# A change to a kernel

A Trainium2 kernel in raw Bass. Each change is traced through the code before it is run; then its result is given, and at the end why.

## The inputs

From the reference program:

~~~python
kernel_name = 'mk_cond_seq_d2_seqx_r4_13ce27'
~~~

The reference program's inputs, by name, type and shape:

~~~text
x: float32 [16, 256, 256]
cond_1024: float32 [16, 256]
mask_BxSxSx11_ik0: int32 [16, 256, 256, 11]
L0_cond_W_self: float32 [256, 512]
L0_cond_b_self: float32 [256]
L0_cond_w_bias: float32 [11]
L0_cond_b_bias: float32 []
L0_cond_Wq: float32 [2, 256, 256]
L0_cond_bq: float32 [2, 256]
L0_cond_Wk: float32 [2, 256, 256]
L0_cond_bk: float32 [2, 256]
L0_cond_Wout: float32 [2, 16, 16, 256]
L0_cond_bout: float32 [2, 256]
L1_cond_mat_qkv_w: float32 [768, 256]
L1_cond_q_bias: float32 [256]
L1_cond_v_bias: float32 [256]
L1_cond_scale_mul: float32 [1, 16, 1, 1]
L1_cond_proj_w: float32 [256, 256]
L1_cond_proj_b: float32 [256]
L1_cond_ada_w: float32 [1536, 256]
L1_cond_ada_b: float32 [1536]
L1_cond_fc1_w: float32 [1024, 256]
L1_cond_fc1_b: float32 [1024]
L1_cond_fc2_w: float32 [256, 1024]
L1_cond_fc2_b: float32 [256]
~~~

## The kernel

This version passes the check below. Parts that the changes do not touch are left out, as marked.

~~~python
from contextlib import ExitStack
import concourse.bass as bass
from concourse import mybir
from concourse.alu_op_type import AluOpType as ALU
F32 = mybir.dt.float32
BF16 = mybir.dt.bfloat16
F32R = mybir.dt.float32r
I32 = mybir.dt.int32
ACT = mybir.ActivationFunctionType
AX_X = mybir.AxisListType.X
P = 128
B, N, F = 16, 256, 256
T = N // P
C2 = F // P
H, HD = 16, 16
HT = P // HD
M, L = 20, 11
G4 = 4 * M
DFF = 1024
# ... lines 20 to 24 left out
SLOT = 16
NSLOT = 6
KROWS = NSLOT * SLOT
HH = T * 2 * H
# ... lines 29 to 31 left out
def ge(eng, sem, value):
    if not isinstance(value, int) or value > 0:
        eng.wait_ge(sem, value)
def turns(turn, eng, stages, first=0, last=B):
    def peeled(i):
        turn(*(i - back if 0 <= i - back < B else None for back in range(stages)), i % 2)
    for i in range(first, 5):
        peeled(i)
    with eng.Fori(0, (B - 6) // 2) as i:
        turn(*(i * 2 + 5 - back for back in range(stages)), 1)
        turn(*(i * 2 + 6 - back for back in range(stages)), 0)
    for i in range(B - 1, last):
        peeled(i)
# ... lines 45 to 48 left out
def build(nc, t):
    with ExitStack() as top:
        def alloc(scope, name, shape, dt=F32):
            return scope.enter_context(nc.sbuf_tensor(name, shape, dt))
        def sems(scope, *names):
            return [scope.enter_context(nc.semaphore(n)) for n in names]
        ps = top.enter_context(nc.psum_tensor("ps", [P, 8, 512], F32))
        x_res = alloc(top, "x_res", [P, B * T, F])
        ident = alloc(top, "ident", [P, P])
        ident_b = alloc(top, "ident_b", [P, P], BF16)
        ones = alloc(top, "ones", [P, P])
        neg_half = alloc(top, "neg_half", [P, 2 * T])
        ln_eps = alloc(top, "ln_eps", [P, 2 * T])
        zero = alloc(top, "zero", [P, 1])
# ... lines 63 to 70 stand in the diff
        b_proj = alloc(top, "b_proj", [P, C2])
        b_fc1 = alloc(top, "b_fc1", [P, DFF // P])
        b_fc2 = alloc(top, "b_fc2", [P, C2])
        head_scale = alloc(top, "head_scale", [P, H])
# ... lines 75 to 99 stand in the diff
            w_x = alloc(graph, "w_x", [P, C2, F])
            w_q = alloc(graph, "w_q", [P, 2, C2, F])
# ... lines 102 to 265 left out
            g = dict(
                x_res=x_res, ident=ident, ones=ones, head_of_row=head_of_row, w_x=w_x, w_q=w_q, b_self=b_self, b_q=b_q,
                b_out_sum=b_out_sum, w_label=w_label, b_label=b_label, q_cond=q_cond, k_all=k_all, v_all=v_all, xT=xT, adj=adj, ada=ada,
                w_ada=w_ada, b_ada=b_ada, silu=silu, ada_in=ada_in, xT_in=xT_in, adj_in=adj_in, ident_b=ident_b, ones_b=ones_b,
                neg_half=neg_half, ln_eps=ln_eps, w_qkv=w_qkv, w_proj=w_proj, bias_qk=bias_qk, b_v=b_v, b_proj=b_proj,
                head_scale=head_scale, late_weights=late_weights, LATE=LATE, place_offset=place_offset, stats=stats,
# ... lines 272 to 282 stand in the diff
    x_in = alloc(scope, "x_in", [P, 2, T, F])
    weighted = alloc(scope, "weighted", [P, E2 * L])
# ... lines 285 to 301 left out
def norm_stats(nc, x_res, b, stats, stats_made):
    for tt in range(T):
        nc.vector.bn_stats(stats[:, tt, :], x_res[:, bass.ds(b * T + tt, 1), :].rearrange("p a f -> p (a f)")).then_inc(stats_made, 1)
def norm_moments(nc, stats, mean_var, mv_made):
    for tt in range(T):
        nc.vector.bn_aggr(mean_var[:, tt, :], stats[:, tt, :]).then_inc(mv_made, 1)
def norm_root(pool, nc, b, mean_var, g, var_eps, rstd, mv_made, eps_made, rstd_made):
    pool.wait_ge(mv_made, T * (b + 1))
# ... lines 310 to 316 stand in the diff
    xT, adj, xT_in, adj_in = g["xT"], g["adj"], g["xT_in"], g["adj_in"]
    ada, w_ada, b_ada, silu, ada_in = g["ada"], g["w_ada"], g["b_ada"], g["silu"], g["ada_in"]
    (x_in, weighted, count, no_edge, label_bias, edge_bias, nz, cond, qT, k_blocks, v_masked, v_blocks, scores, row_max, total, inverse, weightT, mixT) = graph_buffers
    ident_b, ones_b = g["ident_b"], g["ones_b"]
    w_qkv, w_proj, bias_qk = g["w_qkv"], g["w_proj"], g["bias_qk"]
    b_v, b_proj, head_scale = g["b_v"], g["b_proj"], g["head_scale"]
    place_offset, row_head, rest, parts = g["place_offset"], g["row_head"], g["rest"], g["parts"]
    stats, mean_var, var_eps, rstd, x_hat, x1T = g["stats"], g["mean_var"], g["var_eps"], g["rstd"], g["x_hat"], g["x1T"]
    qk, squares, sum_sq, minus_half, root = g["qk"], g["squares"], g["sum_sq"], g["minus_half"], g["root"]
    root_sq, root_err, three_halves = g["root_sq"], g["root_err"], g["three_halves"]
    qkn = squares
    x_arrived = sems(scope, "x_in_arrived_even", "x_in_arrived_odd")
    (sums_mm, nz_made, cond_made, feat_mm, feat_out, q_mm, q_out, kb_made, vm_made, vt_mm,
     vb_made, cnt_made, lab_w, lab_made, neg_made, edge_made, aff_mm, aff_out, edge_max, shifted, weight_exp,
     sum_made, rec_made, norm_made, wT_mm, wT_out, mix_mm, mixT_made, out_mm, x_made, ada_mm, ada_out) = sems(
        scope, "sums_mm", "nz_made_g", "cond_made", "feat_mm", "feat_out", "q_mm", "q_out",
        "kb_made", "vm_made", "vt_mm", "vb_made", "cnt_made", "lab_w", "lab_made", "neg_made", "edge_made",
        "aff_mm", "aff_out", "edge_max", "shifted", "weight_exp", "sum_made", "rec_made", "norm_made", "wT_mm", "wT_out",
# ... lines 335 to 354 stand in the diff
     res_mm, res_made, ones_set, key_ones_in, gated_bias, seeded, pairs_made, blocks_made) = sems(
        scope, "stats_made", "mv_made", "eps_made", "rstd_made", "xhat_made", "xt_mm", "x1_out", "qk_mm", "qk_out", "v_mm",
        "v_out", "sq_made", "ss_made", "root_step", "qkn_made", "qkt_mm", "high_made", "rest_made", "mid_made", "low_made",
        "parts_out", "stack_in", "s_mm", "max_made_a", "m_mm", "m_out", "m_low_in", "m_high_in", "st_mm", "exp_made_a",
        "pv_mm_a", "os_out", "otok_mm", "den_made", "otok_made", "ot_mm", "ot_out", "proj_mm", "proj_out", "res_mm",
# ... lines 360 to 365 stand in the diff
    SLOTS = 10
    GROUPS = 8
    GROUPS_AT = ((), (0,), (1,), (2,), (3,), (4,), (5,), (6,), (7,), ())
    VALUES = (3, 4, 6, 9)
    QK_BANK, PV_BANK, SIDE, COLS = 2, 0, 5, 6
# ... lines 371 to 377 left out
    def _(sp):
# ... lines 379 to 421 left out
        sp.dma_start(x_in[:, 1], t["x"][(B - 1) * N:B * N, :].rearrange("(t p) f -> p t f", p=P)).then_inc(x_arrived[1], 16)
        put_part(0, 0, 0, high_made)
        put_part(0, 0, 1, mid_made)
# ... lines 425 to 431 stand in the diff
        def shift(b, par, d):
            pool.wait_ge(edge_max, 2 * b + d + 1)
            nc.gpsimd.tensor_tensor(scores[:, par, d], scores[:, par, d], row_max[:, d].unsqueeze(3).broadcast_to([P, T, H, M]),
                                    ALU.subtract).then_inc(shifted, 1)
        def normalise(b, par, d):
            pool.wait_ge(rec_made, 2 * b + d + 1)
            nc.gpsimd.tensor_tensor(scores[:, par, d], scores[:, par, d], inverse[:, d].unsqueeze(3).broadcast_to([P, T, H, M]),
                                    ALU.mult).then_inc(norm_made, 1)
# ... lines 440 to 481 left out
        def blocks_of_pairs(f, par):
# ... lines 483 to 493 left out
            for k in range(C2):
                nc.gpsimd.tensor_tensor(key_blocks[:, par, k], key_sums[:, k * KP:(k + 1) * KP].unsqueeze(1).broadcast_to([P, HT, KP]),
                                        row_head[:].unsqueeze(2).broadcast_to([P, HT, KP]), ALU.mult).then_inc(blocks_made, 1)
        def turn(f, b, c, d, par):
# ... lines 498 to 500 left out
            if f is not None:
                roots(f)
# ... lines 503 to 508 stand in the diff
        normalise(B - 1, 1, 0)
        normalise(B - 1, 1, 1)
        roots(0)
        pool.wait_ge(x_made, B)
        nc.gpsimd.memset(v_ones[:, :, :, :, HD:2 * HD], 1.0).then_inc(ones_set, 1)
# ... lines 514 to 520 stand in the diff
            act.wait_ge(shifted, 2 * b + d + 1)
# ... lines 522 to 557 left out
        def shift_scale(n, par, bank=SIDE):
            act.wait_ge(xt_mm, n + 1)
            ge(act, v_mm, n - 1)
            for k in range(C2):
                nc.scalar.activation(x1T[:, par, k, :], halves(ps, bank)[:, k, :], ACT.Identity,
                                     bias=ada[:, 4 * C2 + k, bass.ds(n, 1)],
                                     scale=ada[:, 2 * C2 + k, bass.ds(n, 1)]).then_inc(x1_out, 1)
# ... lines 565 to 589 left out
        def add_bias_v(d):
            act.wait_ge(ot_mm, d + 1)
            ge(act, proj_mm, d)
            for k in range(C2):
                nc.scalar.activation(oT[:, k, :], halves(ps, SIDE)[:, k, :], ACT.Identity, bias=b_v[:, k:k + 1]).then_inc(ot_out, 1)
        def gate(d):
            act.wait_ge(proj_mm, d + 1)
            ge(act, res_mm, d)
            if isinstance(d, int):
                ge(act, gated_bias, C2)
            for k in range(C2):
                nc.scalar.activation(projT[:, k, :], halves(ps, SIDE)[:, k, :], ACT.Identity, bias=b_gated[:, k, bass.ds(d, 1)],
                                     scale=ada[:, k, bass.ds(d, 1)]).then_inc(proj_out, 1)
# ... lines 603 to 612 left out
        def turn(f, b, c, d, par):
            for s in range(SLOTS):
# ... lines 615 to 618 left out
                if following(f) is not None and s == 4:
# ... lines 620 to 625 stand in the diff
                    add_bias_v(d)
# ... lines 627 to 632 left out
                if f is not None and s == 6:
                    high(f, par)
                if f is not None and s == 7:
# ... lines 636 to 641 stand in the diff
        exponentials(B - 1, 1, 0)
# ... lines 643 to 648 left out
        shift_scale(1, 1)
# ... lines 650 to 656 stand in the diff
            dve.wait_ge(x_made, n + 1)
            norm_stats(nc, x_res, n, stats, stats_made)
            dve.wait_ge(stats_made, T * (n + 1))
            norm_moments(nc, stats, mean_var, mv_made)
        def normalise(n):
            dve.wait_ge(rstd_made, n + 1)
            ge(dve, xt_mm, n)
            for tt in range(T):
                nc.vector.tensor_scalar(x_hat[:, tt, :], x_res[:, bass.ds(n * T + tt, 1), :].rearrange("p a f -> p (a f)"),
                                        mean_var[:, tt, 0:1], rstd[:, tt:tt + 1], ALU.subtract, ALU.mult).then_inc(xhat_made, 1)
# ... lines 667 to 777 left out
        def maxima(b, n):
# ... lines 779 to 781 left out
            dve.wait_ge(s_mm, GROUPS * b + n + 1)
# ... lines 783 to 785 left out
        def rests(f, par):
            for w in range(2):
# ... lines 788 to 796 stand in the diff
            for tt in range(T):
                nc.vector.tensor_tensor(o_tok[:, tt, :].rearrange("p (c h d) -> p h c d", c=C2, d=HD),
                                        places[:, tt, :, 0:HD].rearrange("p (h c) d -> p h c d", c=C2),
                                        denom[:, tt, :].rearrange("p (h c) -> p h c", c=C2).unsqueeze(3).broadcast_to([P, HT, C2, HD]),
                                        ALU.mult).then_inc(otok_made, 1)
        def residual(d):
            dve.wait_ge(res_mm, d + 1)
            x = x_res[:, bass.ds(d * T, T), :].rearrange("p t f -> p (t f)")
            nc.vector.tensor_tensor(x, ps[:, SIDE, :], x, ALU.add).then_inc(res_made, 1)
        def turn(f, b, c, d, par):
            ahead = following(f)
            for s in range(SLOTS):
# ... lines 809 to 828 left out
                if f is not None and s == 6:
# ... lines 830 to 835 stand in the diff
        take_qk(0, 0)
# ... lines 837 to 849 left out
        dve.wait_ge(g["late_weights"], g["LATE"])
# ... lines 851 to 857 stand in the diff
            pe.wait_ge(q_out, 4 * b + 2 * d + 2)
# ... lines 859 to 961 left out
        def norm_transposed(n, bank=SIDE):
            pe.wait_ge(xhat_made, T * (n + 1))
            ge(pe, v_out, n - 1)
            for tt in range(T):
                for k in range(C2):
                    mm = nc.tensor.transpose(halves(ps, bank)[:, k, tt * P:(tt + 1) * P], x_hat[:, tt, k * P:(k + 1) * P], ident[:])
            mm.then_inc(xt_mm, 1)
# ... lines 969 to 1027 left out
        def values(c, par, hg):
# ... lines 1029 to 1032 left out
            pe.wait_ge(exp_made, 8 * c + 2 * hg + 2)
            for kt in range(T):
                for j in range(4):
                    place = 4 * hg + j
                    mm = nc.tensor.matmul(halves(ps, PV_BANK)[32 * j:32 * j + 32, hg % 2, :],
                                          v_ones[:, par, kt, HT * (place % 2) + place // 2, :],
# ... lines 1039 to 1055 stand in the diff
            pe.wait_ge(v_out, min(d + 3, B) if isinstance(d, int) else d + 3)
# ... lines 1057 to 1064 left out
        def project(d):
            pe.wait_ge(ot_out, C2 * (d + 1))
            for m in range(C2):
                for k in range(C2):
                    mm = nc.tensor.matmul(halves(ps, SIDE)[:, m, :], w_proj[:, k, m * P:(m + 1) * P], oT[:, k, :],
                                          start=(k == 0), stop=(k == C2 - 1))
            mm.then_inc(proj_mm, 1)
        def residual(d):
            pe.wait_ge(proj_out, C2 * (d + 1))
            for tt in range(T):
                for k in range(C2):
                    mm = nc.tensor.transpose(ps[:, SIDE, (C2 * tt + k) * P:(C2 * tt + k + 1) * P], projT[:, k, tt * P:(tt + 1) * P],
                                             ident[:])
            mm.then_inc(res_mm, 1)
        def turn(f, b, c, d, par):
            for s in range(SLOTS):
# ... lines 1081 to 1102 left out
                if c is not None and s in VALUES:
# ... lines 1104 to 1109 stand in the diff
        weights_of(B - 2, 0, 0)
        pe.wait_ge(x_made, B - 2)
        raw_scores(B - 1, 1, 1)
        pe.wait_ge(g["late_weights"], g["LATE"])
# ... lines 1114 to 1124 left out
        weights_of(B - 1, 1, 1)
# ... lines 1126 to 1386 stand in the diff
           L0_cond_bq, L0_cond_Wk, L0_cond_bk, L0_cond_Wout, L0_cond_bout, L1_cond_mat_qkv_w, L1_cond_q_bias,
# ... lines 1388 to 1420 left out
~~~

## The check

Each version is built for the chip and then run in the instruction-level simulator with its race detector on. The run must end, and the outputs must be finite and agree with the reference within bounds. A version can fail by a data race, a semaphore race, a deadlock, NaN or inf, wrong values, a read of memory that it has not written, or a refusal by the build. The simulator fills memory that was never written with NaN and refuses most reads of bytes that still belong to an earlier tile.

## Change 1, to the kernel above

~~~diff
--- before.py
+++ after.py
@@ -63,8 +63,11 @@
         head_of_row = alloc(top, "head_of_row", [P, HT])
         w_qkv = alloc(top, "w_qkv", [P, C2, 3 * F])
         w_proj = alloc(top, "w_proj", [P, C2, F])
-        w_fc1 = alloc(top, "w_fc1", [P, C2, DFF])
-        w_fc2 = alloc(top, "w_fc2", [P, DFF // P, F])
+        with ExitStack() as loaded:
+            w_fc1 = alloc(loaded, "w_fc1", [P, C2, DFF])
+            w_fc2 = alloc(loaded, "w_fc2", [P, DFF // P, F])
+        w1_low = alloc(top, "w1_low", [P, C2 * DFF], F32R)
+        w2_low = alloc(top, "w2_low", [P, DFF * C2], F32R)
         ada = alloc(top, "ada", [P, 6 * C2, B])
         bias_qk = alloc(top, "bias_qk", [P, 2 * F])
         b_v = alloc(top, "b_v", [P, C2])
@@ -75,25 +78,26 @@
         place_offset = alloc(top, "place_offset", [HT, 2])
         late_weights, = sems(top, "late_weights")
         LATE = 9 * 16
-        stats = alloc(top, "stats", [P, T, 6])
-        mean_var = alloc(top, "mean_var", [P, T, 2])
-        var_eps = alloc(top, "var_eps", [P, T])
-        rstd = alloc(top, "rstd", [P, T])
-        x_hat = alloc(top, "x_hat", [P, T, F])
-        x1T = alloc(top, "x1T", [P, 2, C2, N])
-        qk = alloc(top, "qk", [P, T, 2 * F])
-        squares = alloc(top, "squares", [P, T, 2 * F])
-        sum_sq = alloc(top, "sum_sq", [P, HH])
-        minus_half = alloc(top, "minus_half", [P, HH])
-        root = [alloc(top, f"root{i}", [P, HH]) for i in range(2)]
-        root_sq = alloc(top, "root_sq", [P, HH])
-        root_err = alloc(top, "root_err", [P, HH])
-        three_halves = alloc(top, "three_halves", [P, HH])
-        row_head = alloc(top, "row_head", [P, HT])
-        rest = alloc(top, "rest", [P, 2, C2 * N])
-        w_ada = alloc(top, "w_ada", [P, C2, 6 * F])
+        early = top.enter_context(ExitStack())
+        stats = alloc(early, "stats", [P, T, 6])
+        mean_var = alloc(early, "mean_var", [P, T, 2])
+        var_eps = alloc(early, "var_eps", [P, T])
+        rstd = alloc(early, "rstd", [P, T])
+        x_hat = alloc(early, "x_hat", [P, T, F])
+        x1T = alloc(early, "x1T", [P, 2, C2, N])
+        qk = alloc(early, "qk", [P, T, 2 * F])
+        squares = alloc(early, "squares", [P, T, 2 * F])
+        sum_sq = alloc(early, "sum_sq", [P, HH])
+        minus_half = alloc(early, "minus_half", [P, HH])
+        root = [alloc(early, f"root{i}", [P, HH]) for i in range(2)]
+        root_sq = alloc(early, "root_sq", [P, HH])
+        root_err = alloc(early, "root_err", [P, HH])
+        three_halves = alloc(early, "three_halves", [P, HH])
+        row_head = alloc(early, "row_head", [P, HT])
+        rest = alloc(early, "rest", [P, 2, C2 * N])
+        w_ada = alloc(early, "w_ada", [P, C2, 6 * F])
         parts = w_ada[:].rearrange("p k n -> p (k n)").bitcast(BF16).rearrange("p (a w s n) -> p a w s n", a=2, w=2, s=3)
-        ones_b = alloc(top, "ones_b", [P, H * N * 2 // P], BF16)
+        ones_b = alloc(early, "ones_b", [P, H * N * 2 // P], BF16)
         ada_in, = sems(top, "ada_in")
         xT_in, adj_in = (sems(top, f"{n}_even", f"{n}_odd") for n in ("xT_in", "adj_in"))
         with ExitStack() as graph:
@@ -272,11 +276,9 @@
                 mean_var=mean_var, var_eps=var_eps, rstd=rstd, x_hat=x_hat, x1T=x1T, qk=qk, squares=squares, sum_sq=sum_sq,
                 minus_half=minus_half, root=root, root_sq=root_sq, root_err=root_err, three_halves=three_halves,
                 row_head=row_head, rest=rest, parts=parts)
-        with ExitStack() as attention:
-            graph_and_attention(nc, attention, t, alloc, sems, ps, g, graph_buffers)
-        with ExitStack() as ffn:
-            ffn_block(nc, ffn, t, alloc, sems, ps, dict(
-                x_res=x_res, ident=ident, neg_half=neg_half, ln_eps=ln_eps, zero=zero, w_fc1=w_fc1, w_fc2=w_fc2, ada=ada, b_fc1=b_fc1, b_fc2=b_fc2))
+        attention = top.enter_context(ExitStack())
+        g.update(zero=zero, w_fc1=w_fc1, w_fc2=w_fc2, w1_low=w1_low, w2_low=w2_low, b_fc1=b_fc1, b_fc2=b_fc2)
+        stages(nc, top, early, attention, t, alloc, sems, ps, g, graph_buffers)
 def halves(ps, bank):
     return ps[:, bank, :].rearrange("p (a n) -> p a n", a=2)
 def allocate_graph(alloc, scope):
@@ -310,7 +312,7 @@
     nc.gpsimd.tensor_tensor(var_eps[:], mean_var[:, :, 1], g["ln_eps"][:, 0:T], ALU.add).then_inc(eps_made, 1)
     pool.wait_ge(eps_made, b + 1)
     nc.gpsimd.tensor_tensor(rstd[:], var_eps[:], g["neg_half"][:, 0:T], ALU.pow).then_inc(rstd_made, 1)
-def graph_and_attention(nc, scope, t, alloc, sems, ps, g, graph_buffers):
+def stages(nc, scope, early, attention, t, alloc, sems, ps, g, graph_buffers):
     x_res, ident, ones, head_of_row = g["x_res"], g["ident"], g["ones"], g["head_of_row"]
     w_x, w_q, b_self, b_q, b_out_sum = g["w_x"], g["w_q"], g["b_self"], g["b_q"], g["b_out_sum"]
     w_label, b_label, q_cond, k_all, v_all = g["w_label"], g["b_label"], g["q_cond"], g["k_all"], g["v_all"]
@@ -335,20 +337,62 @@
         "mix_mm", "mixT_made", "out_mm", "x_made", "ada_mm", "ada_out")
     KP = (N + 2) // 3
     parts_dram = nc.dram_tensor("parts_dram", (2, HT, 3, HD, C2 * N), BF16, kind="Internal").ap()
-    key_sums = alloc(scope, "key_sums", [P, C2 * KP])
-    key_blocks = alloc(scope, "key_blocks", [P, 2, C2, HT, KP], BF16)
-    q_stack = alloc(scope, "q_stack", [KROWS + 1, 2, H, N], BF16)
-    k_stack = alloc(scope, "k_stack", [KROWS + 1, 2, H, N], BF16)
-    v_ones = alloc(scope, "v_ones", [P, 2, T, H, 2 * HD])
-    neg_max = alloc(scope, "neg_max", [P, T, H], BF16)
-    neg_maxT = alloc(scope, "neg_maxT", [HT, 2, N], BF16)
-    probsT = alloc(scope, "probsT", [P, 4, 1024])
-    o_sumsT = alloc(scope, "o_sumsT", [P, 2, 2 * N])
-    denom = alloc(scope, "denom", [P, T, H])
-    o_tok = alloc(scope, "o_tok", [P, T, F])
-    oT = alloc(scope, "oT", [P, C2, N])
-    projT = alloc(scope, "projT", [P, C2, N])
-    b_gated = alloc(scope, "b_gated", [P, C2, B])
+    key_sums = alloc(attention, "key_sums", [P, C2 * KP])
+    key_blocks = alloc(attention, "key_blocks", [P, 2, C2, HT, KP], BF16)
+    q_stack = alloc(attention, "q_stack", [KROWS + 1, 2, H, N], BF16)
+    k_stack = alloc(attention, "k_stack", [KROWS + 1, 2, H, N], BF16)
+    v_ones = alloc(attention, "v_ones", [P, 2, T, H, 2 * HD])
+    neg_max = alloc(attention, "neg_max", [P, T, H], BF16)
+    neg_maxT = alloc(attention, "neg_maxT", [HT, 2, N], BF16)
+    probsT = alloc(attention, "probsT", [P, 4, 1024])
+    o_sumsT = alloc(attention, "o_sumsT", [P, 2, 2 * N])
+    denom = alloc(attention, "denom", [P, T, H])
+    o_tok = alloc(attention, "o_tok", [P, T, F])
+    oT = alloc(attention, "oT", [P, C2, N])
+    projT = alloc(attention, "projT", [P, C2, N])
+    b_gated = alloc(attention, "b_gated", [P, C2, B])
+    w1_high = alloc(attention, "w1_high", [P, C2 * DFF], F32R)
+    attention.close()
+    early.close()
+    w_fc1, w_fc2, b_fc1, b_fc2 = g["w_fc1"], g["w_fc2"], g["b_fc1"], g["b_fc2"]
+    w1_low, w2_low = g["w1_low"], g["w2_low"]
+    DT = DFF // P
+    PAIRS = B // 2
+    TT = 2 * T
+    W = 2 * N
+    STEPS = PAIRS * DT
+    LAG, FC1_BANKS, RAW, H_SLOTS = 2, 3, 3, 4
+    LEAD = 2
+    FC1, FC2_BANK, XT_BANK, OUT_BANK = (1, 4, 0), 2, 6, 5
+    CHUNKS = 4
+    FIRST_AT = (5, 7)
+    OUT_AT = (2, 4)
+    NORM_AT = 3
+    stats_f = alloc(scope, "stats_f", [P, TT, 6])
+    mean_var_f = alloc(scope, "mean_var_f", [P, TT, 2])
+    var_eps_f = alloc(scope, "var_eps_f", [P, TT])
+    rstd_f = alloc(scope, "rstd_f", [P, TT])
+    b2_gated = alloc(scope, "b2_gated", [P, B])
+    x_hat_f = alloc(scope, "x_hat_f", [P, TT, F])
+    x2T = alloc(scope, "x2T", [P, C2, W])
+    x2_even = [alloc(scope, f"x2_{n}_even", [P, C2, W], F32R) for n in ("high", "low")]
+    w2_high = alloc(scope, "w2_high", [P, DFF * C2], F32R)
+    hidden = alloc(scope, "hidden", [P, RAW, W])
+    hidden_high = alloc(scope, "hidden_high", [P, H_SLOTS, W], F32R)
+    outT = alloc(scope, "outT_f", [P, C2, W])
+    result = alloc(scope, "result", [P, 2, T * F])
+    x2_odd = [alloc(scope, f"x2_{n}_odd", [P, C2, W], F32R) for n in ("high", "low")]
+    hidden_low = alloc(scope, "hidden_low", [P, H_SLOTS, W], F32R)
+    x2_parts = list(zip(x2_even, x2_odd))
+    hidden_parts = (hidden_high, hidden_low)
+    w1_parts = [w[:].rearrange("p (k n) -> p k n", k=C2) for w in (w1_high, w1_low)]
+    w2_parts = [w[:].rearrange("p (k n) -> p k n", n=F) for w in (w2_high, w2_low)]
+    (stats_made_f, mv_made_f, eps_made_f, rstd_made_f, xhat_made_f, xt_mm_f, x2_out, x2_high, x2_low, fc1_mm, gelu_made, h_high, h_low,
+     fc2_first, fc2_mm, gated_dve, gated_act, back_mm, result_made, w1_split, w2_split, b2_made) = sems(
+        scope, "stats_made_f", "mv_made_f", "eps_made_f", "rstd_made_f", "xhat_made_f", "xt_mm_f", "x2_out", "x2_high",
+        "x2_low", "fc1_mm", "gelu_made", "h_high", "h_low", "fc2_first", "fc2_mm", "gated_dve", "gated_act", "back_mm",
+        "result_made", "w1_split", "w2_split", "b2_made")
+    stored = sems(scope, "stored_even", "stored_odd")
     (stats_made, mv_made, eps_made, rstd_made, xhat_made, xt_mm, x1_out, qk_mm, qk_out, v_mm, v_out, sq_made, ss_made,
      root_step, qkn_made, qkt_mm, high_made, rest_made, mid_made, low_made, parts_out, stack_in, s_mm, max_made, m_mm, m_out,
      m_low_in, m_high_in, st_mm, exp_made, pv_mm, os_out, otok_mm, den_made, otok_made, ot_mm, ot_out, proj_mm, proj_out,
@@ -360,6 +404,10 @@
         "res_made", "ones_set", "key_ones_in", "gated_bias", "seeded", "pairs_made", "blocks_made")
     m_row_in = (m_low_in, m_high_in)
     block = scope.enter_context(nc.Block())
+    def half(x, h):
+        return x[:, h * N:(h + 1) * N]
+    def xt_bank(n, k):
+        return XT_BANK + k if n else FC1[k]
     ADA_AT = (0, 1)
     def feat_at(b):
         return x_res[:, bass.ds(b * T, T), :]
@@ -425,7 +473,13 @@
         sp.wait_ge(x_made, B)
         sp.dma_start(k_stack[KROWS:KROWS + 1].rearrange("o a h n -> o (a h n)").rearrange("o (p e) -> o p e", p=P),
                      ones_b[:]).then_inc(key_ones_in, 16)
-        turns(turn, sp, 4, first=1, last=B + 3)
+        turns(turn, sp, 4, first=1, last=B + 2)
+        for b in range(B):
+            sp.wait_ge(result_made, b + 1)
+            sp.dma_start(t["out"][b * N:(b + 1) * N, :].rearrange("(t p) f -> p t f", p=P),
+                         result[:, b % 2, :].rearrange("p (t f) -> p t f", t=T)).then_inc(stored[b % 2], 16)
+        for par in range(2):
+            sp.wait_ge(stored[par], 16 * (B // 2))
     @block.gpsimd
     def _(pool):
         own = head_of_row[:].unsqueeze(2).broadcast_to([P, HT, M])
@@ -503,6 +557,26 @@
                 blocks_of_pairs(f, par)
                 low_part(f, par, 0)
                 low_part(f, par, 1)
+            if isinstance(c, int) and c == B - 2:
+                pool.wait_ge(g["late_weights"], g["LATE"])
+                split(w_fc1, w1_high, w1_low, w1_split)
+                ffn_root(0)
+            if isinstance(c, int) and c == B - 1:
+                pool.wait_ge(parts_out, 6 * 16 * B)
+                pool.wait_ge(s_mm, GROUPS * B)
+                split(w_fc2, w2_high, w2_low, w2_split)
+        def ffn_root(n):
+            pool.wait_ge(mv_made_f, TT * (n + 1))
+            nc.gpsimd.tensor_tensor(var_eps_f[:], mean_var_f[:, :, 1], g["ln_eps"][:], ALU.add).then_inc(eps_made_f, 1)
+            pool.wait_ge(eps_made_f, n + 1)
+            nc.gpsimd.tensor_tensor(rstd_f[:], var_eps_f[:], g["neg_half"][:], ALU.pow).then_inc(rstd_made_f, 1)
+        def split(w, high, low, made):
+            whole = w[:].rearrange("p k n -> p (k n)")
+            for c in range(CHUNKS):
+                at = slice(c * 2 * N, (c + 1) * 2 * N)
+                nc.gpsimd.tensor_copy(high[:, at], whole[:, at]).then_inc(made, 1)
+                pool.wait_ge(made, 2 * c + 1)
+                nc.gpsimd.tensor_tensor(low[:, at], whole[:, at], high[:, at], ALU.subtract).then_inc(made, 1)
         shift(B - 1, 1, 0)
         norm_root(pool, nc, 1, mean_var, g, var_eps, rstd, mv_made, eps_made, rstd_made)
         shift(B - 1, 1, 1)
@@ -514,7 +588,17 @@
         blocks_of_pairs(0, 0)
         low_part(0, 0, 0)
         low_part(0, 0, 1)
-        turns(turn, pool, 4, first=1, last=B + 3)
+        turns(turn, pool, 4, first=1, last=B + 2)
+        pool.wait_ge(st_mm, 8 * B)
+        for n in range(1, PAIRS):
+            ffn_root(n)
+            for k in range(C2):
+                pool.wait_ge(x2_out, 2 * C2 * n + 2 * (k + 1))
+                ge(pool, fc1_mm, DT * (n - 1))
+                nc.gpsimd.tensor_copy(x2_parts[0][n % 2][:, k, :], x2T[:, k, :]).then_inc(x2_high, 1)
+                pool.wait_ge(x2_high, C2 * n + k + 1)
+                nc.gpsimd.tensor_tensor(x2_parts[1][n % 2][:, k, :], x2T[:, k, :], x2_parts[0][n % 2][:, k, :],
+                                        ALU.subtract).then_inc(x2_low, 1)
     @block.scalar
     def _(act):
         def exponentials(b, par, d):
@@ -620,6 +704,9 @@
                     shift_scale(following(f), 1 - par)
                 if c is not None and s < 8:
                     probabilities(c, s)
+                if isinstance(c, int) and c == B - 1 and s == 2:
+                    act.wait_ge(s_mm, GROUPS * B)
+                    ffn_scale(0)
                 if c is not None and s == 0:
                     take_maxima(c, 1)
                 if d is not None and s == 4:
@@ -636,6 +723,23 @@
                     mid(f, par)
             if c is not None:
                 take_sums(c, 1)
+        def ffn_scale(n):
+            act.wait_ge(xt_mm_f, n + 1)
+            ge(act, x2_low, C2 * n)
+            for k in range(C2):
+                for h in range(2):
+                    b = 2 * n + h
+                    nc.scalar.activation(half(x2T[:, k, :], h), half(ps[:, xt_bank(n, k), :], h), ACT.Identity,
+                                         bias=ada[:, 5 * C2 + k, b:b + 1], scale=ada[:, 3 * C2 + k, b:b + 1]).then_inc(x2_out, 1)
+        def ffn_gate(n):
+            act.wait_ge(fc2_mm, DT * (n + 1))
+            ge(act, back_mm, 2 * n)
+            if n == 0:
+                act.wait_ge(b2_made, 1)
+            for h in range(2):
+                b = 2 * n + h
+                nc.scalar.activation(half(outT[:, 1, :], h), half(ps[:, FC2_BANK + 1, :], h), ACT.Identity,
+                                     bias=b2_gated[:, b:b + 1], scale=ada[:, C2 + 1, b:b + 1]).then_inc(gated_act, 1)
         act.wait_ge(ada_out, 6 * C2)
         shift_scale(0, 0, QK_BANK + 1)
         take_weights(B - 2, 0)
@@ -650,7 +754,24 @@
         take_weights(B - 1, 1)
         high(0, 0)
         mid(0, 0)
-        turns(turn, act, 4, first=1, last=B + 3)
+        turns(turn, act, 4, first=1, last=B + 2)
+        for s in range(STEPS):
+            n, m = s // DT, s % DT
+            act.wait_ge(fc1_mm, s + 1)
+            ge(act, h_low, s - RAW + 1)
+            nc.scalar.activation(hidden[:, s % RAW, :], ps[:, FC1[s % FC1_BANKS], :], ACT.Gelu, bias=b_fc1[:, m:m + 1]).then_inc(gelu_made, 1)
+            act.wait_ge(gelu_made, s + 1)
+            ge(act, fc2_mm, s - H_SLOTS + 1)
+            nc.scalar.activation(hidden_parts[0][:, s % H_SLOTS, :], hidden[:, s % RAW, :], ACT.Copy).then_inc(h_high, 1)
+            if s == 2:
+                add_bias_v(B - 1)
+            if s == 3:
+                gate(B - 1)
+            if m == 1 and n > 0:
+                ffn_gate(n - 1)
+            if m == NORM_AT and n + 1 < PAIRS:
+                ffn_scale(n + 1)
+        ffn_gate(PAIRS - 1)
     @block.vector
     def _(dve):
         def moments(n):
@@ -788,9 +909,9 @@
                 dve.wait_ge(high_made, 2 * f + w + 1)
                 ge(dve, low_made, 2 * f)
                 nc.vector.tensor_tensor(rest[:, w, :], ps[:, QK_BANK + 1 - w, :], parts[:, par, w, 0, :], ALU.subtract).then_inc(rest_made, 1)
-        def divide(d):
+        def divide(d, bank=QK_BANK):
             dve.wait_ge(otok_mm, d + 1)
-            places = ps[:, QK_BANK:QK_BANK + 2, :].rearrange("p t (g d) -> p t g d", d=2 * HD)
+            places = ps[:, bank:bank + 2, :].rearrange("p t (g d) -> p t g d", d=2 * HD)
             nc.vector.reciprocal(denom[:], places[:, :, :, HD]).then_inc(den_made, 1)
             dve.wait_ge(den_made, d + 1)
             ge(dve, ot_mm, d)
@@ -830,6 +951,54 @@
                     rests(f, par)
                 if d is not None and s == 8:
                     residual(d)
+                if isinstance(c, int) and c == B - 2 and s == 9:
+                    statistics(0)
+                    ffn_moments(0)
+                if isinstance(c, int) and c == B - 1:
+                    if s == 0:
+                        dve.wait_ge(s_mm, GROUPS * B)
+                        dve.wait_ge(parts_out, 6 * 16 * B)
+                        dve.wait_ge(low_made, 2 * B)
+                        ffn_normalise(0)
+                        nc.vector.tensor_scalar(b2_gated[:], ada[:, C2 + 1, :], b_fc2[:, 1:2], None, ALU.mult).then_inc(b2_made, 1)
+                    if s == 3:
+                        first_x2(0)
+                        first_x2(1)
+        def statistics(n):
+            for tt in range(TT):
+                nc.vector.bn_stats(stats_f[:, tt, :], x_res[:, n * TT + tt, :]).then_inc(stats_made_f, 1)
+        def ffn_moments(n):
+            dve.wait_ge(stats_made_f, TT * (n + 1))
+            for tt in range(TT):
+                nc.vector.bn_aggr(mean_var_f[:, tt, :], stats_f[:, tt, :]).then_inc(mv_made_f, 1)
+        def ffn_normalise(n):
+            dve.wait_ge(rstd_made_f, n + 1)
+            ge(dve, xt_mm_f, n)
+            for tt in range(TT):
+                nc.vector.tensor_scalar(x_hat_f[:, tt, :], x_res[:, n * TT + tt, :], mean_var_f[:, tt, 0:1], rstd_f[:, tt:tt + 1],
+                                        ALU.subtract, ALU.mult).then_inc(xhat_made_f, 1)
+        def first_x2(k):
+            dve.wait_ge(x2_out, 2 * (k + 1))
+            nc.vector.tensor_copy(x2_parts[0][0][:, k, :], x2T[:, k, :]).then_inc(x2_high, 1)
+            dve.wait_ge(x2_high, k + 1)
+            nc.vector.tensor_tensor(x2_parts[1][0][:, k, :], x2T[:, k, :], x2_parts[0][0][:, k, :], ALU.subtract).then_inc(x2_low, 1)
+        def low_of_hidden(s):
+            dve.wait_ge(h_high, s + 1)
+            ge(dve, fc2_mm, s - H_SLOTS + 1)
+            nc.vector.tensor_tensor(hidden_parts[1][:, s % H_SLOTS, :], hidden[:, s % RAW, :], hidden_parts[0][:, s % H_SLOTS, :],
+                                    ALU.subtract).then_inc(h_low, 1)
+        def ffn_gate(n):
+            dve.wait_ge(fc2_first, n + 1)
+            ge(dve, back_mm, 2 * n)
+            for h in range(2):
+                b = 2 * n + h
+                nc.vector.tensor_scalar(half(outT[:, 0, :], h), half(ps[:, FC2_BANK, :], h), b_fc2[:, 0:1], ada[:, C2, b:b + 1],
+                                        ALU.add, ALU.mult).then_inc(gated_dve, 1)
+        def add_residual(b):
+            dve.wait_ge(back_mm, b + 1)
+            ge(dve, stored[b % 2], 16 * (b // 2))
+            nc.vector.tensor_tensor(result[:, b % 2, :], ps[:, OUT_BANK, :], x_res[:, b * T:(b + 1) * T, :].rearrange("p t f -> p (t f)"),
+                                    ALU.add).then_inc(result_made, 1)
         graph_scores(B - 1, 1, 0)
         moments(1)
         graph_scores(B - 1, 1, 1)
@@ -851,7 +1020,28 @@
         for k in range(C2):
             nc.vector.tensor_scalar(b_gated[:, k, :], ada[:, k, :], b_proj[:, k:k + 1], None, ALU.mult).then_inc(gated_bias, 1)
         rests(0, 0)
-        turns(turn, dve, 4, first=1, last=B + 3)
+        turns(turn, dve, 4, first=1, last=B + 2)
+        for s in range(STEPS):
+            n, m = s // DT, s % DT
+            if m == 1 and n > 0:
+                ffn_gate(n - 1)
+            if m in (3, 5) and n > 0:
+                add_residual(2 * (n - 1) + (m - 3) // 2)
+            low_of_hidden(s)
+            if s == 1:
+                divide(B - 1, COLS)
+            if s == 4:
+                residual(B - 1)
+            if n + 1 < PAIRS:
+                if m == 0:
+                    statistics(n + 1)
+                if m == 1:
+                    ffn_moments(n + 1)
+                if m == 2:
+                    ffn_normalise(n + 1)
+        ffn_gate(PAIRS - 1)
+        add_residual(B - 2)
+        add_residual(B - 1)
     @block.tensor
     def _(pe):
         def raw_scores(b, par, d):
@@ -1039,17 +1229,19 @@
                                           probsT[:, (2 * hg + j // 2) % 4, (j % 2) * 2 * N + kt * N:(j % 2) * 2 * N + (kt + 1) * N],
                                           start=(kt == 0), stop=(kt == T - 1))
             mm.then_inc(pv_mm, 1)
-        def output_tokens(d, f):
+        def output_tokens(d, f, bank=QK_BANK):
             pe.wait_ge(os_out, 2 * (d + 1))
             if f is not None:
                 pe.wait_ge(qk_out, T * (f + 1))
             else:
                 pe.wait_ge(rest_made, 2 * B)
                 ge(pe, otok_made, T * d)
+                if bank == COLS:
+                    pe.wait_ge(exp_made, 8 * B)
             for tt in range(T):
                 for hg in range(4):
                     o = (hg % 2) * N + tt * P
-                    mm = nc.tensor.transpose(ps[:, QK_BANK + tt, hg * P:(hg + 1) * P], o_sumsT[:, hg // 2, o:o + P], ident[:])
+                    mm = nc.tensor.transpose(ps[:, bank + tt, hg * P:(hg + 1) * P], o_sumsT[:, hg // 2, o:o + P], ident[:])
             mm.then_inc(otok_mm, 1)
         def output_channels(d, f):
             pe.wait_ge(otok_made, T * (d + 1))
@@ -1104,6 +1296,64 @@
                     values(c, par, VALUES.index(s))
                 if d is not None and s == 7:
                     residual(d)
+                if isinstance(c, int) and c == B - 1:
+                    if s == 1:
+                        ffn_norm(0)
+                    if s in FIRST_AT:
+                        first(FIRST_AT.index(s))
+        PASSES = ((0, 0), (0, 1), (1, 0))
+        def ffn_norm(n):
+            pe.wait_ge(xhat_made_f, TT * (n + 1))
+            if n == 0:
+                pe.wait_ge(m_out, 2 * B)
+            if n == 1:
+                pe.wait_ge(otok_made, T * B)
+            ge(pe, x2_out, 2 * C2 * n)
+            for k in range(C2):
+                for tt in range(TT):
+                    mm = nc.tensor.transpose(ps[:, xt_bank(n, k), tt * P:(tt + 1) * P], x_hat_f[:, tt, k * P:(k + 1) * P], ident[:])
+            mm.then_inc(xt_mm_f, 1)
+        def first(s):
+            n, m = s // DT, s % DT
+            if m == 0:
+                pe.wait_ge(x2_high, C2 * (n + 1))
+                pe.wait_ge(x2_low, C2 * (n + 1))
+            if s == 0:
+                pe.wait_ge(w1_split, 2 * CHUNKS)
+            if s == LEAD:
+                pe.wait_ge(os_out, 2 * B)
+            ge(pe, gelu_made, s - FC1_BANKS + 1)
+            for k in range(C2):
+                for i, j in PASSES:
+                    mm = nc.tensor.matmul(ps[:, FC1[s % FC1_BANKS], :], w1_parts[i][:, k, m * P:(m + 1) * P], x2_parts[j][n % 2][:, k, :],
+                                          start=(k == 0 and i + j == 0), stop=(k == C2 - 1 and i == 1))
+            mm.then_inc(fc1_mm, 1)
+        def second(s):
+            n, m = s // DT, s % DT
+            pe.wait_ge(h_high, s + 1)
+            pe.wait_ge(h_low, s + 1)
+            if s == 0:
+                pe.wait_ge(w2_split, 2 * CHUNKS)
+            for k in range(C2):
+                if m == 0:
+                    ge(pe, gated_act if k else gated_dve, 2 * n)
+                for i, j in PASSES:
+                    mm = nc.tensor.matmul(ps[:, FC2_BANK + k, :], w2_parts[i][:, m, k * P:(k + 1) * P], hidden_parts[j][:, s % H_SLOTS, :],
+                                          start=(m == 0 and i + j == 0), stop=(m == DT - 1 and i == 1))
+                if m == DT - 1 and k == 0:
+                    mm.then_inc(fc2_first, 1)
+            mm.then_inc(fc2_mm, 1)
+        def back_to_tokens(b):
+            pe.wait_ge(gated_dve, 2 * (b // 2) + b % 2 + 1)
+            pe.wait_ge(gated_act, 2 * (b // 2) + b % 2 + 1)
+            ge(pe, result_made, b)
+            if b == 0:
+                pe.wait_ge(res_made, B)
+            for tt in range(T):
+                for k in range(C2):
+                    o = (b % 2) * N + tt * P
+                    mm = nc.tensor.transpose(ps[:, OUT_BANK, (C2 * tt + k) * P:(C2 * tt + k + 1) * P], outT[:, k, o:o + P], ident[:])
+            mm.then_inc(back_mm, 1)
         raw_scores(B - 1, 1, 0)
         pe.wait_ge(q_out, 2 * C2 * B)
         norm_transposed(0, QK_BANK + 1)
@@ -1126,261 +1376,25 @@
         graph_channels(B - 1, 1, B)
         graph_tokens(B - 1, B)
         split_qk(0, None)
-        turns(turn, pe, 4, first=1, last=B + 3)
-def ffn_block(nc, scope, t, alloc, sems, ps, g):
-    x_res, ident, ada = g["x_res"], g["ident"], g["ada"]
-    w_fc1, w_fc2, b_fc1, b_fc2 = g["w_fc1"], g["w_fc2"], g["b_fc1"], g["b_fc2"]
-    DT = DFF // P
-    PAIRS = B // 2
-    TT = 2 * T
-    W = 2 * N
-    STEPS = PAIRS * DT
-    LAG, FC1_BANKS, RAW, SLOTS = 2, 3, 3, 4
-    FC2_BANK, XT_BANK, OUT_BANK = 3, 5, 7
-    CHUNK = 2
-    OUT_AT = (2, 4)
-    NORM_AT = 3
-    stats = alloc(scope, "stats_f", [P, TT, 6])
-    mean_var = alloc(scope, "mean_var_f", [P, TT, 2])
-    var_eps = alloc(scope, "var_eps_f", [P, TT])
-    rstd = alloc(scope, "rstd_f", [P, TT])
-    x_hat = alloc(scope, "x_hat_f", [P, TT, F])
-    w1_parts = [alloc(scope, f"w1_{n}", [P, C2, DFF], F32R) for n in ("high", "low")]
-    w2_parts = [alloc(scope, f"w2_{n}", [P, DT, F], F32R) for n in ("high", "low")]
-    x2T = alloc(scope, "x2T", [P, C2, W])
-    x2_parts = [alloc(scope, f"x2_{n}", [P, 2, C2, W], F32R) for n in ("high", "low")]
-    hidden = alloc(scope, "hidden", [P, RAW, W])
-    hidden_parts = [alloc(scope, f"hidden_{n}", [P, SLOTS, W], F32R) for n in ("high", "low")]
-    b2_gated = alloc(scope, "b2_gated", [P, B])
-    outT = alloc(scope, "outT_f", [P, C2, W])
-    result = alloc(scope, "result", [P, 2, T * F])
-    (stats_made, mv_made, eps_made, rstd_made, xhat_made, xt_mm, x2_out, x2_high, x2_low, fc1_mm, gelu_made, h_high, h_low,
-     fc2_first, fc2_mm, gated_dve, gated_act, out_mm, result_made, w1_high, w1_low, w2_high, w2_low, b2_made) = sems(
-        scope, "stats_made_f", "mv_made_f", "eps_made_f", "rstd_made_f", "xhat_made_f", "xt_mm_f", "x2_out", "x2_high",
-        "x2_low", "fc1_mm", "gelu_made", "h_high", "h_low", "fc2_first", "fc2_mm", "gated_dve", "gated_act", "out_mm_f",
-        "result_made", "w1_high", "w1_low", "w2_high", "w2_low", "b2_made")
-    stored = sems(scope, "stored_even", "stored_odd")
-    block = scope.enter_context(nc.Block())
-    def w1_chunk(w, c):
-        return w[:, :, c * CHUNK * P:(c + 1) * CHUNK * P]
-    def w2_chunk(w, c):
-        return w[:, c * CHUNK:(c + 1) * CHUNK, :]
-    def half(x, h):
-        return x[:, h * N:(h + 1) * N]
-    @block.sync
-    def _(sp):
-        for b in range(B):
-            sp.wait_ge(result_made, b + 1)
-            sp.dma_start(t["out"][b * N:(b + 1) * N, :].rearrange("(t p) f -> p t f", p=P),
-                         result[:, b % 2, :].rearrange("p (t f) -> p t f", t=T)).then_inc(stored[b % 2], 16)
-        for par in range(2):
-            sp.wait_ge(stored[par], 16 * (B // 2))
-    @block.gpsimd
-    def _(pool):
-        def root(n):
-            pool.wait_ge(mv_made, TT * (n + 1))
-            nc.gpsimd.tensor_tensor(var_eps[:], mean_var[:, :, 1], g["ln_eps"][:], ALU.add).then_inc(eps_made, 1)
-            pool.wait_ge(eps_made, n + 1)
-            nc.gpsimd.tensor_tensor(rstd[:], var_eps[:], g["neg_half"][:], ALU.pow).then_inc(rstd_made, 1)
-        root(0)
-        for n in range(1, PAIRS):
-            root(n)
-            for k in range(C2):
-                pool.wait_ge(x2_out, 2 * C2 * n + 2 * (k + 1))
-                ge(pool, fc1_mm, DT * (n - 1))
-                nc.gpsimd.tensor_copy(x2_parts[0][:, n % 2, k, :], x2T[:, k, :]).then_inc(x2_high, 1)
-                pool.wait_ge(x2_high, C2 * n + k + 1)
-                nc.gpsimd.tensor_tensor(x2_parts[1][:, n % 2, k, :], x2T[:, k, :], x2_parts[0][:, n % 2, k, :],
-                                        ALU.subtract).then_inc(x2_low, 1)
-    @block.scalar
-    def _(act):
-        def shift_scale(n):
-            act.wait_ge(xt_mm, n + 1)
-            ge(act, x2_low, C2 * n)
-            for k in range(C2):
-                for h in range(2):
-                    b = 2 * n + h
-                    nc.scalar.activation(half(x2T[:, k, :], h), half(ps[:, XT_BANK + k, :], h), ACT.Identity,
-                                         bias=ada[:, 5 * C2 + k, b:b + 1], scale=ada[:, 3 * C2 + k, b:b + 1]).then_inc(x2_out, 1)
-        def gate(n):
-            act.wait_ge(fc2_mm, DT * (n + 1))
-            ge(act, out_mm, 2 * n)
-            if n == 0:
-                act.wait_ge(b2_made, 1)
-            for h in range(2):
-                b = 2 * n + h
-                nc.scalar.activation(half(outT[:, 1, :], h), half(ps[:, FC2_BANK + 1, :], h), ACT.Identity,
-                                     bias=b2_gated[:, b:b + 1], scale=ada[:, C2 + 1, b:b + 1]).then_inc(gated_act, 1)
-        def w1_up(c):
-            nc.scalar.activation(w1_chunk(w1_parts[0], c), w1_chunk(w_fc1, c), ACT.Copy).then_inc(w1_high, 1)
-        def w2_up(c):
-            nc.scalar.activation(w2_chunk(w2_parts[0], c), w2_chunk(w_fc2, c), ACT.Copy).then_inc(w2_high, 1)
-        w1_up(0)
-        w1_up(1)
-        shift_scale(0)
-        for s in range(STEPS):
-            n, m = s // DT, s % DT
-            act.wait_ge(fc1_mm, s + 1)
-            ge(act, h_low, s - RAW + 1)
-            nc.scalar.activation(hidden[:, s % RAW, :], ps[:, s % FC1_BANKS, :], ACT.Gelu, bias=b_fc1[:, m:m + 1]).then_inc(gelu_made, 1)
-            act.wait_ge(gelu_made, s + 1)
-            ge(act, fc2_mm, s - SLOTS + 1)
-            nc.scalar.activation(hidden_parts[0][:, s % SLOTS, :], hidden[:, s % RAW, :], ACT.Copy).then_inc(h_high, 1)
-            if s == 0:
-                w2_up(0)
-                w1_up(2)
-            if s == 1:
-                w2_up(1)
-                w1_up(3)
-            if s == 3:
-                w2_up(2)
-            if s == 5:
-                w2_up(3)
-            if m == 1 and n > 0:
-                gate(n - 1)
-            if m == NORM_AT and n + 1 < PAIRS:
-                shift_scale(n + 1)
-        gate(PAIRS - 1)
-    @block.vector
-    def _(dve):
-        def statistics(n):
-            for tt in range(TT):
-                nc.vector.bn_stats(stats[:, tt, :], x_res[:, n * TT + tt, :]).then_inc(stats_made, 1)
-        def moments(n):
-            dve.wait_ge(stats_made, TT * (n + 1))
-            for tt in range(TT):
-                nc.vector.bn_aggr(mean_var[:, tt, :], stats[:, tt, :]).then_inc(mv_made, 1)
-        def normalise(n):
-            dve.wait_ge(rstd_made, n + 1)
-            ge(dve, xt_mm, n)
-            for tt in range(TT):
-                nc.vector.tensor_scalar(x_hat[:, tt, :], x_res[:, n * TT + tt, :], mean_var[:, tt, 0:1], rstd[:, tt:tt + 1],
-                                        ALU.subtract, ALU.mult).then_inc(xhat_made, 1)
-        def w1_down(c):
-            dve.wait_ge(w1_high, c + 1)
-            nc.vector.tensor_tensor(w1_chunk(w1_parts[1], c), w1_chunk(w_fc1, c), w1_chunk(w1_parts[0], c),
-                                    ALU.subtract).then_inc(w1_low, 1)
-        def w2_down(c):
-            dve.wait_ge(w2_high, c + 1)
-            nc.vector.tensor_tensor(w2_chunk(w2_parts[1], c), w2_chunk(w_fc2, c), w2_chunk(w2_parts[0], c),
-                                    ALU.subtract).then_inc(w2_low, 1)
-        def first_x2(k):
-            dve.wait_ge(x2_out, 2 * (k + 1))
-            nc.vector.tensor_copy(x2_parts[0][:, 0, k, :], x2T[:, k, :]).then_inc(x2_high, 1)
-            dve.wait_ge(x2_high, k + 1)
-            nc.vector.tensor_tensor(x2_parts[1][:, 0, k, :], x2T[:, k, :], x2_parts[0][:, 0, k, :], ALU.subtract).then_inc(x2_low, 1)
-        def hidden_low(s):
-            dve.wait_ge(h_high, s + 1)
-            ge(dve, fc2_mm, s - SLOTS + 1)
-            nc.vector.tensor_tensor(hidden_parts[1][:, s % SLOTS, :], hidden[:, s % RAW, :], hidden_parts[0][:, s % SLOTS, :],
-                                    ALU.subtract).then_inc(h_low, 1)
-        def gate(n):
-            dve.wait_ge(fc2_first, n + 1)
-            ge(dve, out_mm, 2 * n)
-            for h in range(2):
-                b = 2 * n + h
-                nc.vector.tensor_scalar(half(outT[:, 0, :], h), half(ps[:, FC2_BANK, :], h), b_fc2[:, 0:1], ada[:, C2, b:b + 1],
-                                        ALU.add, ALU.mult).then_inc(gated_dve, 1)
-        def add_residual(b):
-            dve.wait_ge(out_mm, b + 1)
-            ge(dve, stored[b % 2], 16 * (b // 2))
-            nc.vector.tensor_tensor(result[:, b % 2, :], ps[:, OUT_BANK, :], x_res[:, b * T:(b + 1) * T, :].rearrange("p t f -> p (t f)"),
-                                    ALU.add).then_inc(result_made, 1)
-        statistics(0)
-        moments(0)
-        nc.vector.tensor_scalar(b2_gated[:], ada[:, C2 + 1, :], b_fc2[:, 1:2], None, ALU.mult).then_inc(b2_made, 1)
-        w1_down(0)
-        normalise(0)
-        w1_down(1)
-        first_x2(0)
-        first_x2(1)
-        for s in range(STEPS):
-            n, m = s // DT, s % DT
-            if m == 1 and n > 0:
-                gate(n - 1)
-            if m in (3, 5) and n > 0:
-                add_residual(2 * (n - 1) + (m - 3) // 2)
-            hidden_low(s)
-            if s == 0:
-                w2_down(0)
-                w1_down(2)
-            if s == 1:
-                w2_down(1)
-                w1_down(3)
-            if s == 3:
-                w2_down(2)
-            if s == 5:
-                w2_down(3)
-            if n + 1 < PAIRS:
-                if m == 0:
-                    statistics(n + 1)
-                if m == 1:
-                    moments(n + 1)
-                if m == 2:
-                    normalise(n + 1)
-        gate(PAIRS - 1)
-        add_residual(B - 2)
-        add_residual(B - 1)
-    @block.tensor
-    def _(pe):
-        PASSES = ((0, 0), (0, 1), (1, 0))
-        def norm_transposed(n):
-            pe.wait_ge(xhat_made, TT * (n + 1))
-            ge(pe, x2_out, 2 * C2 * n)
-            for k in range(C2):
-                for tt in range(TT):
-                    mm = nc.tensor.transpose(ps[:, XT_BANK + k, tt * P:(tt + 1) * P], x_hat[:, tt, k * P:(k + 1) * P], ident[:])
-            mm.then_inc(xt_mm, 1)
-        def first(s):
-            n, m = s // DT, s % DT
-            if m == 0:
-                pe.wait_ge(x2_high, C2 * (n + 1))
-                pe.wait_ge(x2_low, C2 * (n + 1))
-            if n == 0 and m % CHUNK == 0:
-                pe.wait_ge(w1_high, m // CHUNK + 1)
-                pe.wait_ge(w1_low, m // CHUNK + 1)
-            ge(pe, gelu_made, s - FC1_BANKS + 1)
-            for k in range(C2):
-                for i, j in PASSES:
-                    mm = nc.tensor.matmul(ps[:, s % FC1_BANKS, :], w1_parts[i][:, k, m * P:(m + 1) * P], x2_parts[j][:, n % 2, k, :],
-                                          start=(k == 0 and i + j == 0), stop=(k == C2 - 1 and i == 1))
-            mm.then_inc(fc1_mm, 1)
-        def second(s):
-            n, m = s // DT, s % DT
-            pe.wait_ge(h_high, s + 1)
-            pe.wait_ge(h_low, s + 1)
-            if n == 0 and m % CHUNK == 0:
-                pe.wait_ge(w2_high, m // CHUNK + 1)
-                pe.wait_ge(w2_low, m // CHUNK + 1)
-            for k in range(C2):
-                if m == 0:
-                    ge(pe, gated_act if k else gated_dve, 2 * n)
-                for i, j in PASSES:
-                    mm = nc.tensor.matmul(ps[:, FC2_BANK + k, :], w2_parts[i][:, m, k * P:(k + 1) * P], hidden_parts[j][:, s % SLOTS, :],
-                                          start=(m == 0 and i + j == 0), stop=(m == DT - 1 and i == 1))
-                if m == DT - 1 and k == 0:
-                    mm.then_inc(fc2_first, 1)
-            mm.then_inc(fc2_mm, 1)
-        def back_to_tokens(b):
-            pe.wait_ge(gated_dve, 2 * (b // 2) + b % 2 + 1)
-            pe.wait_ge(gated_act, 2 * (b // 2) + b % 2 + 1)
-            ge(pe, result_made, b)
-            for tt in range(T):
-                for k in range(C2):
-                    o = (b % 2) * N + tt * P
-                    mm = nc.tensor.transpose(ps[:, OUT_BANK, (C2 * tt + k) * P:(C2 * tt + k + 1) * P], outT[:, k, o:o + P], ident[:])
-            mm.then_inc(out_mm, 1)
-        norm_transposed(0)
-        for s in range(STEPS + LAG):
+        turns(turn, pe, 4, first=1, last=B + 2)
+        for s in range(LEAD, STEPS + LAG):
             n, m = s // DT, s % DT
             if s < STEPS:
                 first(s)
+            if s == 2:
+                output_tokens(B - 1, None, COLS)
+            if s == 3:
+                output_channels(B - 1, None)
+            if s == 4:
+                project(B - 1)
+            if s == 5:
+                residual(B - 1)
             if s >= LAG:
                 second(s - LAG)
             if m in OUT_AT and 0 < n < PAIRS:
                 back_to_tokens(2 * (n - 1) + OUT_AT.index(m))
             if m == NORM_AT and n + 1 < PAIRS:
-                norm_transposed(n + 1)
+                ffn_norm(n + 1)
         back_to_tokens(B - 2)
         back_to_tokens(B - 1)
 def kernel(x, cond_1024, mask_BxSxSx11_ik0, L0_cond_W_self, L0_cond_b_self, L0_cond_w_bias, L0_cond_b_bias, L0_cond_Wq,
~~~

### Trace

1. The hunks in order.
 - Top allocations: `w_fc1` and `w_fc2` sit in a scope that closes, then `w1_low` and `w2_low` are allocated.
 - `stats` through `ones_b` move to scope `early`.
 - `ffn_block` disappears, and `stages` gets both halves in one Block.
 - Attention buffers go to `attention` with `w1_high` last. Both scopes close, then the FFN buffers are allocated. FC1 uses banks 1, 4, 0; FC2 uses 2, 3; XT 6, 7; OUT 5.
 - SP, Pool, ACT, DVE and PE end `turns` at `B + 2`. The last d work and the FFN go by hand into turns c = B-2 and B-1 and the loops after them.
 - `divide` and `output_tokens` take a bank.

2. Weight aliasing. `w_fc1` is 2·1024·4 = 8192 bytes per partition, and `w1_low` is 2048·4 = 8192. `w_fc2` and `w2_low` are 8192 each. In stack order, low lies exactly on its source. Does `split` lose data? Chunk c copies `whole[:, at]` to high, waits `2 * c + 1`, then writes low = whole - high at the same columns. It is elementwise in place, with 4 chunks of 512 = 2048. The wait values 1, 3, 5, 7 each need every earlier increment, all from Pool. PE waits for `2 * CHUNKS` = 8. Before the split Pool waits for `late_weights`; which loads that counts is left out. No loss.

3. Map from the base of `early`, in bytes without padding.
 - x_hat 80-2128, x1T -6224, qk -10320, squares -14416, roots -16208, row_head -16240, rest -20336, parts -32624, ones_b -32752.
 - key_sums -33440, key_blocks -38944, q_stack -55328, k_stack -71712, v_ones -79904, then the others to b_gated at 107872, w1_high -116064.
 - FFN: small buffers 0-224, x_hat_f -4320, x2T -8416, x2_even high -12512, low -16608, w2_high -24800, hidden -30944, hidden_high -39136, outT -43232, result -47328, x2_odd -55520, hidden_low -63712.
 - The FFN stays below v_ones, probsT, o_sumsT, o_tok, oT, projT and w1_high, so the late attention of batch 15 keeps its buffers. The old `ffn` scope reached about 121 KB from the same base, so space does not grow by this.

4. Small buffers. At i = 16 (c = 14, s = 9) DVE writes `stats_f`, by this unpadded map over stats, mean_var, var_eps, rstd and the head of x_hat. Is x_hat of n = 15 still being read? DVE's `maxima` for b = 15 waits for `s_mm`, which comes after PE's transposes of n = 15. The Trainium skill's TensorE page says matmuls complete in program order. `normalise` had already waited for `rstd_made`. Closed as far as the printed lines reach.

5. x_hat_f at c = 15, s = 0: DVE waits `s_mm` 128, `parts_out` 1536, `low_made` 32. This covers x1T (V is made before the last of those scores; `v_out` is also demanded by `output_channels`), rest and parts.

6. w2_high over rest and parts: Pool waits `parts_out` and `s_mm`. ACT's `mid` reads of rest precede the DMA of the mid parts, which `parts_out` counts. hidden over parts: ACT waits `fc1_mm` 1, which needs `x2_high`, from DVE after `parts_out`.

7. hidden_high slot 3 ends at 39136, inside q_stack. Are the transposed scores finished? ACT issues it after `probabilities(15, 7)`, whose input is the last `st_mm`. hidden_low in k_stack is written after `h_high`, so the same order holds. x2_odd, whose tail touches k_stack, is guarded by `pool.wait_ge(st_mm, 8 * B)`. outT and result come later still.

8. PSUM early. `ffn_norm(0)` writes banks 1 and 4, after `xhat_made_f` (DVE past its last maxima) and `m_out` 32. `first(0)` and `first(1)` reuse them after `x2_high` 2, so ACT's reads are over. `first(2)` takes bank 0 after `os_out` 32. Then `gelu_made` >= s - 2 frees the bank of step s - 3: s = 3 needs 1, s = 63 needs 61. Correct.

9. PSUM late. `output_tokens(15, None, COLS)` writes 6 and 7 after `exp_made` 128. `ffn_norm(1)` waits `otok_made` 32, so divide has read them. `second(0)` writes 2 and 3 after `h_low` 1, which DVE makes after its whole last turn, including `divide(14)`. Bank 5 carries channels, project and residual of 15, then `back_to_tokens(0)` waits `res_made` 16. No two engines meet on a bank.

10. Can the interleaving deadlock? In turn 17, PE s = 1 waits DVE s = 0, which waits Pool's root from turn 16, which waits DVE's moments at s = 9 of turn 16. ACT s = 2 waits PE s = 1; DVE s = 3 waits ACT s = 2; PE s = 5 waits DVE s = 3. This is acyclic in the printed lines.

11. The loop's first trips. PE s = 2: `first(2)`, tokens, `second(0)` (h_low 1). DVE s = 1: low(1), divide waits PE s = 2. PE s = 3: `first(3)` (gelu 1), channels (otok 32), `second(1)` (h_low 2, made before divide), `ffn_norm(1)` (xhat 8 from DVE s = 2). ACT s = 2: add_bias_v waits PE s = 3. PE s = 4: project waits ACT s = 2; `second(2)` needs h_low 3, from DVE s = 2. ACT s = 3: gate waits PE s = 4, then `ffn_scale(1)`. PE s = 5: residual waits ACT s = 3; `second(3)` needs h_low 4. DVE s = 4: low(4) needs `fc2_mm` 1, then residual. No cycle.

12. Middle and last. Step 20 (n = 2, m = 4): back_to_tokens(3) needs gated counts 4, made at m = 1 by both engines. Pool n = 2 waits `fc1_mm` 8 before overwriting even x2. Statistics(7) at s = 48 reads batches 14 and 15; residual(15) is ordered by `res_made` 16, `back_mm` and `add_residual(0)` at s = 11. The ends are ffn_gate(7), back 14 and 15, and SP with `stored` 128 each.

13. Semaphores shared by engines: `x2_high` and `x2_low` take DVE for n = 0 and Pool from n = 1. Pool starts only at `x2_out` 6, which ACT reaches after `x2_low` 2, so DVE's waits of 1 and 2 cannot be met by Pool. New operands are legal: Pool touches only SBUF, and F32R is written by copy and subtract.

14. Does dropping turn i = 18 lose work? PE tokens, channels, project and residual, ACT add_bias_v and gate, DVE divide and residual all reappear. Any d work of SP or Pool would be in lines left out; none is printed.

15. Nothing faulty is found. The riskiest new access is `w2_high` with `hidden` and `hidden_high` over parts and q_stack while attention ends; `pool.wait_ge(parts_out, 6 * 16 * B)` and ACT's last `st_mm` wait close it. What remains is the left-out bank use and d work. The forecast is a pass.

Verdict before the run: it passes the check (chance of passing: 80 in 100).

### Result

The version passed the check.

## Why change 1 passed

A near version failed with a data race:

~~~text
RaceCondition: Single-core race (core 0)
WRITE(b2_gated) without proper synchronization with prior op READ(k_stack) which is PE instruction #2729, but this WRITE is only synchronized with PE instructions through #2720.
Prior Instruction I-6434 :  PE Matmult wait:S[exp_made_a]>=120 out=[dt.float32@ps_set+3072:[[4096, 128], [1, 256]]] in=[dt.bfloat16@q_stack_set+4096:[[8192, 97], [1, 256]], dt.bfloat16@k_stack_set+4096:[[8192, 97], [1, 128]]] start_tensor_calc=True stop_tensor_calc=True tile_size=(128, 128) tile_position=(0, 0) 
[cut]
~~~

From that version to this one:

~~~diff
--- before.py
+++ after.py
@@ -373,4 +373,5 @@
     var_eps_f = alloc(scope, "var_eps_f", [P, TT])
     rstd_f = alloc(scope, "rstd_f", [P, TT])
+    b2_gated = alloc(scope, "b2_gated", [P, B])
     x_hat_f = alloc(scope, "x_hat_f", [P, TT, F])
     x2T = alloc(scope, "x2T", [P, C2, W])
@@ -383,5 +384,4 @@
     x2_odd = [alloc(scope, f"x2_{n}_odd", [P, C2, W], F32R) for n in ("high", "low")]
     hidden_low = alloc(scope, "hidden_low", [P, H_SLOTS, W], F32R)
-    b2_gated = alloc(scope, "b2_gated", [P, B])
     x2_parts = list(zip(x2_even, x2_odd))
     hidden_parts = (hidden_high, hidden_low)
~~~

By the code, FFN buffers reuse attention addresses, so each write must be ordered after the last read of the bytes below it. The case that the near run shows is `b2_gated`. DVE writes it in turn c = 15 at s = 0, after `dve.wait_ge(s_mm, GROUPS * B)`, `parts_out` and `low_made`. These come after the row scores of batch 15, but not after its transposed scores, which PE still has to issue.

Here `b2_gated = alloc(scope, "b2_gated", [P, B])` stands after `rstd_f`, at bytes 160 to 224 from the base of `early`. Those bytes belonged to `x_hat` (80 to 2128). PE's transposes of it for batch 15 precede those scores, so `s_mm` 128 covers the read.

In the near version the same line stood after `hidden_low`. Everything from `x_hat_f` on was then 64 bytes lower, which put `b2_gated` at 63648 to 63712. `k_stack` spans 55328 to 71712, and its odd half begins at 63520. The message's read starts at `k_stack_set+4096`, that is 8192 bytes in, and takes 128 bf16 values: 63520 to 63776. It waits for `exp_made_a` 120 and writes bank 6, so it belongs to the transposed scores of batch 15. The message says that the write was ordered only through PE #2720, and the read is #2729.

On a chip. No chip run of this version is shown, and a pass in the simulator leaves that open.

The trace in hindsight. Steps 3 to 5 carried the forecast: the byte map, the last reads of `x_hat`, and DVE's waits at s = 0. The map recounts exactly, including `hidden_low` to 63712 and `k_stack` to 71712.

The gap is `b2_gated`: step 3 includes it in "small buffers 0-224", but step 4 tests only `stats_f`, and step 5 goes on from `x_hat_f` to `x2T` and `x2_even` without naming it. The same `s_mm` wait closes it. Step 15 named `w2_high`, `hidden` and `hidden_high` as riskiest, while the near run failed on `b2_gated`.

Steps 2, 4, 10, 14 and 15 rested partly on left-out lines. For the simulator, the pass settles the doubts about left-out bank use and d work.

To carry over. When scopes are merged so that new buffers reuse bytes of a stage still running, map every new buffer, even a 64-byte one, onto the old buffers. Check that the waits before its first write reach the last reader of exactly those bytes.
